# A change to a kernel

A Trainium2 kernel in raw Bass. Each change is traced through the code before it is run; then its result is given, and at the end why.

## The inputs

From the reference program:

~~~python
kernel_name = 'mk_adj_preln_d1_adj_r2_30c0c3'
_drawn_inputs = setup_inputs
def setup_inputs(seed: int=0):
    np.random.seed(seed)
    _w = jnp.asarray
    def _rec_inputs():
        import jax
        import jax.numpy as jnp
        _gk = jax.random.key(seed)
        x = -0.0002422 + 1 * jax.random.normal(jax.random.fold_in(_gk, 1), (8, 1024, 128), jnp.float32)
        _a = jax.random.bernoulli(jax.random.fold_in(_gk, 2), 0.00195312, (8, 1024, 1024))
        adj = _a.astype(jnp.int32)
        return (x, adj)
    x, adj = _rec_inputs()
    def _L0_gnn_setup():
        import jax, jax.numpy as jnp
        import numpy as np
        NEG_INF = -9000000000000000.0
        LEAKY_SLOPE = 0.2
        key = jax.random.key(seed)
        k1, k2, k3, k4, k5, k6 = jax.random.split(key, 6)
        B, N, D = (256, 200, 128)
        hidden = jax.random.normal(k1, (B, N, D), dtype=jnp.float32)
        adj = jax.random.randint(k2, (B, N, N), 0, 5, dtype=jnp.int32)
        a0 = jax.random.normal(k3, (D,), dtype=jnp.float32)
        a1 = jax.random.normal(k4, (D,), dtype=jnp.float32)
        a2 = jax.random.normal(k5, (D,), dtype=jnp.float32)
        a3 = jax.random.normal(k6, (D,), dtype=jnp.float32)
        return {'hidden': hidden, 'adj': adj, 'a0': a0, 'a1': a1, 'a2': a2, 'a3': a3}
    _L0_gnn_all = _L0_gnn_setup()
    _L0_gnn_in = {k: v for k, v in _L0_gnn_all.items() if k in ('a0', 'a1', 'a2', 'a3')}
    del _L0_gnn_all
    return {'x': x, 'adj': adj, 'L0_gnn_a0': _L0_gnn_in['a0'], 'L0_gnn_a1': _L0_gnn_in['a1'], 'L0_gnn_a2': _L0_gnn_in['a2'], 'L0_gnn_a3': _L0_gnn_in['a3']}
def setup_inputs(seed=0):
    import zlib
    import numpy as np
    out = dict(_drawn_inputs(seed))
    spreads = {}
    factors = {}
    for name, (base, spread) in spreads.items():
        noise = np.random.default_rng([zlib.crc32(name.encode()), seed]).standard_normal(out[name].shape)
        drawn = base * np.exp(spread * noise) if base else spread * noise
        out[name] = jnp.asarray(drawn.astype(out[name].dtype))
    for name, factor in factors.items():
        out[name] = (out[name] * factor).astype(out[name].dtype)
    return out
~~~

## The kernel

This version passes the check below. Parts that the changes do not touch are left out, as marked.

~~~python
from contextlib import ExitStack
import concourse.bass as bass
from concourse import mybir
F32 = mybir.dt.float32
F32R = mybir.dt.float32r
I32 = mybir.dt.int32
U32 = mybir.dt.uint32
I8 = mybir.dt.int8
ALU = mybir.AluOpType
ACT = mybir.ActivationFunctionType
AX_X = mybir.AxisListType.X
P = 128
SLOPE = 0.2
EPS = 1e-5
BIG = 2.0 ** 90
ZERO = 64
OTHER_BITS = 0x3E3E3E3E
TOP = 70.0
BOTTOM = 87.0
LEAST_PER_A = SLOPE * 128.0
SEED = 2.0 ** -106
LEAST_SUM = 2.0 ** -71
def build(nc, x, adj, a0, a1, a2, a3, out):
    B, N, D = x.shape
    T = N // P
    G = B * T
    assert D == P and N == 1024 and B == 8
    HALF = N // 2
    HT = T // 2
    RIGHT_LAG, LEFT_LAG, LAG = 10, 11, 12
    ADJ_SLOTS = 3
    W8_SLOTS = 16
    XS = 5
    HS = 4
    RS = 2
    PS = 3
    W = D + 2
    PER_BANK = 3
    BANKS = (range(0, 3), range(3, 6), range(6, 8))
    WARM_UP = 22
    KEEP_UP = 6
    LAST = G + LAG
    WIDTH = [N - P * t for t in range(T)]
    ORDER = (0, 1, 7, 2, 6, 3, 5, 4)
    OFFSET = {t: sum(WIDTH[o] for o in ORDER[:j]) for j, t in enumerate(ORDER)}
    UPPER = sum(WIDTH)
    PIECES = UPPER // HALF
    assert UPPER % HALF == 0
    CHUNKS = (PIECES + 1) // 2
    CHUNK_OF = (0, 1, 2, 3, 4, 3, 2, 1)
    def parts(k):
        lo, hi = k * HALF, (k + 1) * HALF
        return [(t, max(lo, OFFSET[t]) - OFFSET[t], min(hi, OFFSET[t] + WIDTH[t]) - OFFSET[t]) for t in ORDER
                if OFFSET[t] < hi and OFFSET[t] + WIDTH[t] > lo]
    def pieces(s):
        c, r = s // T, s % T
        return [c * PIECES + k for k in ((0, 1) if r == 0 else (r + 1,))]
    def lefts_to(n):
        return n // T * (T - 1) + n % T
    ACT_PACKS = (1, 7)
    def packs_to(g):
        on_act = sum(g // T + (g % T >= t) for t in ACT_PACKS)
        return g + 1 - on_act, on_act
    ctx = ExitStack()
    with ctx:
        def sb(name, shape, dt=F32):
            return ctx.enter_context(nc.sbuf_tensor(name, shape, dt))
        def ps(name, shape, dt=F32):
            return ctx.enter_context(nc.psum_tensor(name, shape, dt))
        def sem(name):
            return ctx.enter_context(nc.semaphore(name))
        ident = sb("ident", [P, P])
        tiny = sb("tiny", [P, P], F32R)
        neg_half = sb("neg_half", [P, T])
        a_col = sb("a_col", [P, 4])
# ... lines 76 to 79 left out
        wide = sb("wide", [P, P])
        x_sb = sb("x_sb", [P, XS, T, D])
        h_sb = sb("h_sb", [P, HS, T, W])
        hT_hi = sb("hT_hi", [P, 2, N], F32R)
        hT_lo = sb("hT_lo", [P, 2, N], F32R)
        haT_hi = sb("haT_hi", [P, 2, N], F32R)
# ... lines 86 to 100 left out
        top = sb("top", [P, 1])
        lowest = sb("lowest", [P, 1])
        e_shift = sb("e_shift", [P, B])
        neg_shift = sb("neg_shift", [P, B])
        pm = sb("pm", [P, PS, N])
        hs4 = sb("hs4", [P, 4, D + 1])
        hs2 = sb("hs2", [P, 2, D + 1])
        hs1 = sb("hs1", [P, W])
        hs_hi = sb("hs_hi", [P, W], F32R)
        hs_lo = sb("hs_lo", [P, W], F32R)
        agg_sb = sb("agg_sb", [P, T, W])
        inv = sb("inv", [P, B, T])
        in_doubt = sb("in_doubt", [P, B, T])
# ... lines 114 to 119 left out
        left = ps("left", [P, N])
        acc = ps("acc", [P, 3, HALF])
        turn = ps("turn", [P, HALF])
        FIRST_TURN = (turn[:, :], acc[:, 2])
# ... lines 124 to 144 left out
        hi_ready = sem("hi_ready")
# ... lines 146 to 148 left out
        spread = sem("spread")
# ... lines 150 to 156 left out
        top_ready = sem("top_ready")
# ... lines 158 to 162 left out
        codes_ready = sem("codes_ready")
        odd_ready = sem("odd_ready")
# ... lines 165 to 169 left out
        halved = sem("halved")
        summed = sem("summed")
# ... lines 172 to 214 left out
        def e_piece(k):
            at = k % PIECES * HALF
            return e_sb[:, k // PIECES % 3, at:at + HALF]
        def e_tile(g):
            at = OFFSET[g % T]
            return e_sb[:, g // T % 3, at:at + WIDTH[g % T]]
        def codes(n):
            return w_t[:, n % T // HT].bitcast(I8).rearrange("p (v e) -> p v e", e=4)[:, :, n % HT]
        def acc_block(i, n=D + 1):
            return acc[:, i // PER_BANK, i % PER_BANK * W:i % PER_BANK * W + n]
        def acc_rows(k, n):
            return acc[:, k, 0:n * W].rearrange("p (t w) -> p t w", w=W)[:, :, 0:D + 1]
        def pack_views(g):
            return (w8[:, g % W8_SLOTS].rearrange("p (q w e) -> p q e w", q=2, e=4),
                    adj_sb[:, g // 2 % ADJ_SLOTS, g % 2].rearrange("p (q e w) -> p q e w", q=2, e=4).bitcast(U32))
        def await_pack(eng, g):
            eng.wait_ge(adj_loaded[g // 2 % ADJ_SLOTS], 16 * (g // 2 // ADJ_SLOTS + 1))
            if g >= W8_SLOTS:
                eng.wait_ge(codes_turned, 4 * ((g - W8_SLOTS) // T) + 4)
        def stand_alone(eng):
            eng.sem_inc(waits_taken, 1)
        with nc.Block() as block:
            @block.sync
            def _(eng):
                def load_x(c):
                    if c >= XS:
                        eng.wait_ge(o_ready, 2 * (c - XS) + 2)
                    eng.dma_start(x_sb[:, c % XS], x_v[c]).then_inc(x_loaded[c % XS], 16)
                def load_adj(u):
                    if u >= ADJ_SLOTS:
                        by_pool, by_act = packs_to(2 * (u - ADJ_SLOTS) + 1)
                        eng.wait_ge(packed, by_pool)
                        if by_act:
                            eng.wait_ge(packed_by_act, by_act)
                    slot = u % ADJ_SLOTS
                    b, t = 2 * u // T, 2 * u % T
                    eng.dma_start(adj_sb[:, slot], adj_v[b, :, t:t + 2, :]).then_inc(adj_loaded[slot], 16)
                def store(b):
                    eng.wait_ge(o_ready, 2 * b + 2)
                    eng.dma_start(out_v[b], o_sb[:, :, :]).then_inc(stored, 16)
                eng.dma_start(x_sb[:, 0, 0:HT], x_v[0, :, 0:HT]).then_inc(first_x_loaded, 16)
                eng.dma_start(x_sb[:, 0, HT:T], x_v[0, :, HT:T]).then_inc(x_loaded[0], 16)
                for i, a in enumerate((a0, a1, a2, a3)):
                    eng.dma_start(a_col[:, i:i + 1], a.rearrange("(d o) -> d o", o=1)).then_inc(a_loaded, 16)
                load_x(1)
                load_adj(0)
                load_adj(1)
                load_x(2)
                load_adj(2)
                for s in range(-1, LAST):
                    if s % 2 and (s + 7) // 2 < G // 2:
                        load_adj((s + 7) // 2)
                    if s in (4, 10):
                        load_x(3 if s == 4 else 4)
                    if s >= 24 and s % T == 0 and s // T - 3 < B - 1:
                        b = s // T - 3
                        store(b)
                        if b + XS < B:
                            load_x(b + XS)
                for b in range((LAST - 1) // T - 2, B - 1):
                    store(b)
# ... lines 276 to 293 left out
            def _(eng):
                def pack(g):
                    await_pack(eng, g)
                    codes_of, adj_of = pack_views(g)
                    eng.tensor_scalar(codes_of, adj_of, 1.0, float(ZERO), ALU.mult, ALU.add).then_inc(packed, 1)
                def norm_factors(c, half, mv_sem, mom_sem, rstd_sem, shift_sem):
                    cols = slice(half * HT, (half + 1) * HT)
                    at = c % 2 if type(c) is int else 0
                    eng.wait_ge(mv_sem, c * T + (half + 1) * HT)
                    if type(c) is not int:
                        stand_alone(eng)
                    elif c >= 2:
                        eng.wait_ge(h_ready, (c - 2) * T + (half + 1) * HT)
                    eng.tensor_scalar(neg_mean[:, cols], mv[:, at, cols, 0], -1.0, 0.0, ALU.mult, ALU.add).then_inc(mom_sem, 1)
                    eng.tensor_scalar(var_eps[:, cols], mv[:, at, cols, 1], EPS, 1.0, ALU.add, ALU.mult).then_inc(mom_sem, 1)
                    eng.wait_ge(mom_sem, 4 * c + 2 * half + 2)
                    eng.tensor_tensor(rstd[:, at, cols], var_eps[:, cols], neg_half[:, cols], ALU.pow).then_inc(rstd_sem, 1)
                    eng.wait_ge(rstd_sem, 2 * c + half + 1)
                    eng.tensor_tensor(shift[:, at, cols], neg_mean[:, cols], rstd[:, at, cols], ALU.mult).then_inc(shift_sem, 1)
                def halve_rows(c):
                    rows = h_sb[:, c % HS]
                    eng.wait_ge(h_ready, (c + 1) * T)
                    eng.tensor_tensor(hs4[:, :, :], rows[:, 0:4, 0:D + 1], rows[:, 4:8, 0:D + 1], ALU.add).then_inc(halved, 1)
                def sum_rows(c):
                    eng.wait_ge(halved, 2 * c + 1)
                    eng.tensor_tensor(hs2[:, :, :], hs4[:, 0:2], hs4[:, 2:4], ALU.add).then_inc(halved, 1)
                    eng.wait_ge(halved, 2 * c + 2)
                    eng.tensor_tensor(hs1[:, 0:D + 1], hs2[:, 0], hs2[:, 1], ALU.add).then_inc(summed, 1)
                def round_sum(c):
                    eng.wait_ge(summed, c + 1)
                    if c:
                        eng.wait_ge(seeded, c)
                    eng.tensor_copy(hs_hi[:, :], hs1[:, :]).then_inc(rounded, 1)
                    eng.wait_ge(rounded, 2 * c + 1)
                    eng.tensor_tensor(hs_lo[:, :], hs1[:, :], hs_hi[:, :].bitcast(F32), ALU.subtract).then_inc(rounded, 1)
                def scale(b, half):
                    tiles = slice(half * HT, (half + 1) * HT)
                    if half == 0:
                        eng.wait_ge(inv_ready, b + 1)
                        if b:
                            eng.wait_ge(stored, 16 * b)
                    eng.tensor_tensor(o_sb[:, tiles], agg_sb[:, tiles, 0:D],
                                      inv[:, b, tiles].unsqueeze(2).to_broadcast([P, HT, D]), ALU.mult).then_inc(scaled, 1)
                def add_x(b, half):
                    tiles = slice(half * HT, (half + 1) * HT)
                    eng.wait_ge(scaled, 2 * b + half + 1)
                    eng.tensor_tensor(o_sb[:, tiles], o_sb[:, tiles], x_sb[:, b % XS, tiles], ALU.add).then_inc(o_ready, 1)
                eng.memset(ident[:, :], 0.0).then_inc(zeroed, 1)
                eng.memset(neg_half[:, :], -0.5).then_inc(zeroed, 1)
                eng.wait_ge(zeroed, 2)
# ... lines 344 to 346 left out
                eng.memset(tiny[:, :].bitcast(F32), SEED).then_inc(zeroed, 1)
                eng.memset(hs1[:, D + 1:W], 0.0).then_inc(zeroed, 1)
                for half in range(2):
                    norm_factors(0, half, mv_ready, moments_ready, rstd_ready, shift_ready)
# ... lines 351 to 353 left out
                for s in range(LAST):
                    r = s % T
                    if RIGHT_LAG <= s < G + RIGHT_LAG:
                        eng.wait_ge(right_done, s - RIGHT_LAG + 1)
                    if s + 2 < G and (s + 2) % T not in ACT_PACKS:
                        pack(s + 2)
                    b = (s - LAG) // T - 1
                    if r == 4 and 0 <= b < B - 1:
                        scale(b, 0)
                    if r == 5 and 0 <= b < B - 1:
                        scale(b, 1)
                    if r == 6 and 0 <= b < B - 1:
                        add_x(b, 0)
                    if r == 7 and 0 <= b < B - 1:
                        add_x(b, 1)
                    if r == 5 and s // T + 2 < B:
                        norm_factors(s // T + 2, 0, mv_ready, moments_ready, rstd_ready, shift_ready)
                    if r == 0 and s >= T and s // T + 1 < B:
                        norm_factors(s // T + 1, 1, mv_ready, moments_ready, rstd_ready, shift_ready)
                    if r == 1 and s // T < B:
                        halve_rows(s // T)
                    if r == 2 and s // T < B:
# ... lines 376 to 384 left out
            def _(eng):
                def turn_h(c, half):
                    eng.wait_ge(h_ready, c * T + (half + 1) * HT)
                    bank = turn
                    if c == 0:
                        bank = FIRST_TURN[half]
                    else:
                        eng.wait_ge(lo_ready, 2 * c + half)
                        if half == 0 and c >= 2:
                            eng.wait_ge(codes_ready, 4 * (c - 2) + 4)
                            eng.wait_ge(odd_ready, 4 * (c - 2) + 5)
                    for j in range(HT):
                        ins = eng.transpose(bank[:, j * P:(j + 1) * P], h_sb[:, c % HS, half * HT + j, 0:D], ident[:, :])
                    ins.then_inc(turned, 1)
                def spread_a():
                    eng.wait_ge(wide_ready, 1)
                    eng.transpose(left[:, 0:P], wide[:, :], ident[:, :]).then_inc(spread, 1)
                def spread_max(b):
                    eng.wait_ge(wide_ready, b + 2)
                    eng.wait_ge(codes_ready, 4 * b + 2)
                    eng.wait_ge(odd_ready, 4 * b + 3)
                    eng.transpose(turn[:, 0:P], wide[:, :], ident[:, :]).then_inc(spread, 1)
                def turn_codes(c, q, half):
                    tile = c * T + half * HT
                    by_pool, by_act = packs_to(tile + HT - 1)
                    eng.wait_ge(packed, by_pool)
                    eng.wait_ge(packed_by_act, by_act)
                    if half:
                        eng.wait_ge(codes_ready, 4 * c + 2 * q + 1)
                        eng.wait_ge(odd_ready, 4 * c + 2 * q + 2)
                    elif q:
                        eng.wait_ge(top_ready, c + 1)
                    else:
                        eng.wait_ge(lo_ready, min(2 * c + 4, 2 * B))
                        if c == B - 1:
                            eng.wait_ge(codes_ready, 4 * c)
                            eng.wait_ge(odd_ready, 4 * c + 1)
                    for i in range(HT):
                        ins = eng.transpose(turn[:, i * P:(i + 1) * P],
                                            w8[:, (tile + i) % W8_SLOTS, q * HALF:(q + 1) * HALF].bitcast(F32), ident[:, :])
                    ins.then_inc(codes_turned, 1)
                def score(i):
                    c, k = i // PIECES, i % PIECES
                    eng.wait_ge(lo_ready, 2 * c + (1 if k == 0 else 2))
                    if i >= 2:
                        eng.wait_ge(leaky_ready, i - 1)
                    at = 0
                    for t, lo, hi in parts(k):
                        rows = slice(t * P, (t + 1) * P)
                        cols = slice(t * P + lo, t * P + hi)
                        for n, (lhs, rhs) in enumerate(((haT_lo, hT_hi), (haT_hi, hT_lo), (haT_hi, hT_hi))):
                            ins = eng.matmul(scores[:, i % 2, at:at + hi - lo], lhs[:, c % 2, rows], rhs[:, c % 2, cols],
                                             start=(n == 0), stop=(n == 2))
                        at += hi - lo
                    ins.then_inc(scores_ready, 1)
                def turn_left(n):
                    b, t = n // T, n % T
                    eng.wait_ge(e_ready, CHUNKS * b + min(t, CHUNKS))
                    if n > 1:
                        eng.wait_ge(left_done, lefts_to(n) - 1)
                    else:
                        eng.wait_ge(room_ready, 1)
                    for i in range(t):
                        ins = eng.transpose(left[:, i * P:(i + 1) * P], e_tile(b * T + i)[:, (t - i) * P:(t - i + 1) * P],
                                            ident[:, :])
                    ins.then_inc(left_ready, 1)
                def add_seed(b):
                    eng.wait_ge(rounded, 2 * b + 2)
                    for k, tiles in enumerate(BANKS):
                        if b:
                            eng.wait_ge(evicted, 3 * (b - 1) + k + 1)
                        else:
                            eng.wait_ge(lo_ready, 2)
                        n = len(tiles)
                        for part, sums in enumerate((hs_lo, hs_hi)):
                            ins = eng.matmul(acc[:, k, 0:n * W], tiny[:, :], sums[:, :].unsqueeze(1).to_broadcast([P, n, W]),
                                             start=(part == 0), stop=False, skip_group_check=True)
                    ins.then_inc(seeded, 1)
                def add_block(n, i):
                    return eng.matmul(acc_block(i), pm[:, n % PS, i * P:(i + 1) * P], h_sb[:, n // T % HS, n % T, 0:D + 1],
                                      start=False, stop=(n % T == T - 1), skip_group_check=True)
                def await_products(n):
                    eng.wait_ge(right_done, n + 1)
                    if n % T:
                        eng.wait_ge(left_done, lefts_to(n))
                def aggregate(n):
                    await_products(n)
                    for i in range(T):
                        ins = add_block(n, i)
                        if n % T == T - 1 and i in (2, 5):
                            ins.then_inc(acc_ready, 1)
                    ins.then_inc(agg_done, 1)
                def aggregate_last():
                    await_products(G - 1)
                    for i in range(T):
                        add_block(G - 2, i)
                        ins = add_block(G - 1, i)
                        if i in (2, 5):
                            ins.then_inc(acc_ready, 1)
                    ins.then_inc(agg_done, 1)
# ... lines 485 to 488 left out
                    turn_h(0, half)
                for _ in range(KEEP_UP):
                    eng.matmul(acc[:, 0, 0:P], ident[:, :], ident[:, :], start=True, stop=True)
                eng.wait_ge(zeroed, 5)
                for s in range(LAST):
                    c, r = s // T, s % T
                    if r == 0 and 1 <= c <= B:
                        spread_max(c - 1)
                    if s < G:
                        for i in pieces(s):
                            score(i)
                    if s == 1:
                        spread_a()
                    if LEFT_LAG <= s < G + LEFT_LAG and (s - LEFT_LAG) % T:
                        turn_left(s - LEFT_LAG)
                    if s >= LAG and (s - LAG) % T == 0:
                        add_seed((s - LAG) // T)
                    if LAG <= s < LAST - 2:
                        aggregate(s - LAG)
                    elif s == LAST - 1:
                        aggregate_last()
                    if r in (1, 2) and 1 <= c <= B:
                        turn_codes(c - 1, 1, r - 1)
                    if r in (3, 4) and c + 1 < B:
                        turn_h(c + 1, r - 3)
                    if r in (5, 6) and c < B:
                        turn_codes(c, 0, r - 5)
                eng.wait_ge(lane_ready, 1)
                eng.transpose(turn[0:1, 0:P], lane[:, :], ident[:, :]).then_inc(lanes_turned, 1)
                eng.wait_ge(flag_ready, 1)
                with eng.If(eng.value_load(flag[0:1, 0:1]) != 0):
                    eng.sem_inc(g_agg_ready, 1)
                    with eng.Fori(0, B) as b:
# ... lines 522 to 529 left out
                        for t in range(T):
                            eng.wait_ge(g_lo_ready, b * 2 + 3)
                            eng.wait_ge(g_rows_lo, b * T + t + 1)
                            stand_alone(eng)
                            eng.transpose(turn[:, 0:P], h_sb[:, 0, t, 0:D], ident[:, :]).then_inc(g_rows_turned, 1)
                            eng.wait_ge(g_rows_lo, b * T + t + 2)
                            stand_alone(eng)
# ... lines 537 to 559 left out
            def _(eng):
                def normalise(c, tiles):
                    for t in tiles:
                        if t % HT == 0:
                            eng.wait_ge(shift_ready, 2 * c + t // HT + 1)
                        if c >= HS:
                            eng.wait_ge(agg_done, (c - HS) * T + t + 1)
                        nc.scalar.activation(h_sb[:, c % HS, t, 0:D], x_sb[:, c % XS, t], ACT.Relu, bias=shift[:, c % 2, t:t + 1],
                                             scale=rstd[:, c % 2, t:t + 1]).then_inc(h_ready, 1)
                def round_hT(c, half, bank):
                    cols = slice(half * HALF, (half + 1) * HALF)
                    eng.wait_ge(turned, c * 2 + half + 1)
                    nc.scalar.copy(hT_hi[:, c % 2, cols], bank)
                    nc.scalar.activation(haT_hi[:, c % 2, cols], bank, ACT.Copy, scale=a_col[:, 0:1]).then_inc(hi_ready, 1)
                def below_zero(i):
                    eng.wait_ge(scores_ready, i + 1)
                    if i >= RS:
                        eng.wait_ge(leaky_ready, i - RS + 1)
                    nc.scalar.activation(below[:, i % RS], scores[:, i % 2], ACT.Relu, scale=SLOPE - 1.0).then_inc(below_ready, 1)
                def exponential(b, chunk):
                    lo, hi = chunk * N, min((chunk + 1) * N, UPPER)
                    eng.wait_ge(neg_shift_ready, b + 1)
                    nc.scalar.activation(e_sb[:, b % 3, lo:hi], e_sb[:, b % 3, lo:hi], ACT.Exp,
                                         bias=neg_shift[:, b:b + 1]).then_inc(e_ready, 1)
                def keep_codes(c, q, half):
                    eng.wait_ge(codes_turned, 4 * c + 2 * q + half + 1)
                    if c:
                        n = (c - 1) * T + q * HT + HT - 1
                        eng.wait_ge(right_done, n + 1)
                        eng.wait_ge(left_done, lefts_to(n))
                    nc.scalar.copy(w_t[:, q, half * HALF:(half + 1) * HALF], turn[:, :]).then_inc(codes_ready, 1)
                def pack(g):
                    await_pack(eng, g)
                    codes_of, adj_of = pack_views(g)
                    nc.scalar.activation(codes_of, adj_of, ACT.Copy, bias=float(ZERO)).then_inc(packed_by_act, 1)
                def evict(b):
                    if b:
                        eng.wait_ge(scaled, 2 * b)
                    for k, tiles in enumerate(BANKS):
                        if k < 2:
                            eng.wait_ge(acc_ready, 2 * b + k + 1)
                        else:
                            eng.wait_ge(agg_done, (b + 1) * T)
                        n = len(tiles)
                        nc.scalar.copy(agg_sb[:, tiles[0]:tiles[0] + n, 0:D + 1], acc_rows(k, n)).then_inc(evicted, 1)
                eng.preload_act_table(ACT.Exp)
                normalise(0, range(T))
                eng.wait_ge(a_loaded, 64)
                for half in range(2):
                    round_hT(0, half, FIRST_TURN[half])
                pack(1)
                for s in range(LAST):
                    c, r = s // T, s % T
                    if s < G:
                        for i in pieces(s):
                            below_zero(i)
                    if s < 3:
                        normalise(1, ((0, 1, 2), (3, 4, 5), (6, 7))[s])
                    if r in (4, 5) and c + 1 < B:
                        round_hT(c + 1, r - 4, turn[:, :])
                    if r < CHUNKS and 1 <= c <= B:
                        exponential(c - 1, r)
                    if s + 2 < G and (s + 2) % T in ACT_PACKS:
                        pack(s + 2)
                    if r in (6, 7) and c + 2 < B:
                        normalise(c + 2, (2 * r - 12, 2 * r - 11))
                    if r in (1, 2) and 1 <= c and c + 1 < B:
                        normalise(c + 1, (2 * r + 2, 2 * r + 3))
                    if r in (2, 3) and 1 <= c <= B:
                        keep_codes(c - 1, 1, r - 2)
                    if r in (6, 7) and c < B:
                        keep_codes(c, 0, r - 6)
                    b = (s - LAG) // T
                    if r == 3 and 0 <= b < B - 1 and s >= LAG + T - 1:
                        evict(b)
                eng.wait_ge(flag_ready, 1)
                with eng.If(eng.value_load(flag[0:1, 0:1]) != 0):
                    with eng.Fori(0, B) as b:
                        for half in range(2):
                            eng.wait_ge(g_shift_ready, b * 2 + half + 1)
                            eng.wait_ge(g_agg_ready, b * T + 1)
                            stand_alone(eng)
                            for t in range(half * HT, (half + 1) * HT):
                                nc.scalar.activation(h_sb[:, 0, t, 0:D], x_sb[:, 0, t], ACT.Relu, bias=shift[:, 0, t:t + 1],
                                                     scale=rstd[:, 0, t:t + 1]).then_inc(g_h_ready, 1)
                        for half in range(2):
                            cols = slice(half * HALF, (half + 1) * HALF)
                            eng.wait_ge(g_turned, b * 2 + half + 1)
                            stand_alone(eng)
                            nc.scalar.copy(hT_hi[:, 0, cols], turn[:, :]).then_inc(g_hi_ready, 1)
                        for t in range(T):
                            eng.wait_ge(g_rows_turned, b * T + t + 1)
# ... lines 652 to 661 left out
                            for j in range(2):
                                eng.wait_ge(g_pT_ready, (b * T + t) * 2 + j + 1)
                                stand_alone(eng)
                                nc.scalar.copy(g_probT[:, j * HALF:(j + 1) * HALF], acc[:, j]).then_inc(g_probT_ready, 1)
            @block.vector
            def _(eng):
                def statistics(c, tiles):
                    for t in tiles:
                        eng.bn_stats(stats[:, t], x_sb[:, c % XS, t]).then_inc(stats_ready, 1)
                    eng.wait_ge(stats_ready, c * T + tiles[-1] + 1)
                    if c >= 2:
                        eng.wait_ge(moments_ready, 4 * (c - 2) + 2 * (tiles[-1] // HT) + 2)
                    for t in tiles:
                        eng.bn_aggr(mv[:, c % 2, t], stats[:, t]).then_inc(mv_ready, 1)
                def split_hT(c, half, bank):
                    cols = slice(half * HALF, (half + 1) * HALF)
                    eng.wait_ge(hi_ready, c * 2 + half + 1)
                    eng.tensor_tensor(hT_lo[:, c % 2, cols], bank, hT_hi[:, c % 2, cols].bitcast(F32), ALU.subtract)
                    eng.scalar_tensor_tensor(haT_lo[:, c % 2, cols], bank, a_col[:, 0:1], haT_hi[:, c % 2, cols].bitcast(F32),
                                             op0=ALU.mult, op1=ALU.subtract).then_inc(lo_ready, 1)
                def leaky_scores(i):
                    b, k = i // PIECES, i % PIECES
                    if b >= 3 and k == 0:
                        eng.wait_ge(left_ready, lefts_to((b - 3) * T + T - 1))
                    eng.wait_ge(below_ready, i + 1)
                    eng.tensor_tensor_reduce(e_piece(i), scores[:, i % 2], below[:, i % RS], 1.0, -3.0e38, ALU.add, ALU.max,
                                             row_max[:, b % 2, k:k + 1]).then_inc(leaky_ready, 1)
                def batch_max(b):
                    eng.wait_ge(leaky_ready, (b + 1) * PIECES)
                    eng.tensor_reduce(lane_max[:, :], row_max[:, b % 2], AX_X, ALU.max).then_inc(lane_max_ready, 1)
                    eng.wait_ge(lane_max_ready, b + 1)
                    eng.wait_ge(spread, b + 1)
                    eng.tensor_copy(wide[:, :], lane_max[:, 0:1].to_broadcast([P, P])).then_inc(wide_ready, 1)
                def batch_shift(b):
                    eng.wait_ge(spread, b + 2)
                    eng.tensor_reduce(top[:, :], turn[:, 0:P], AX_X, ALU.max).then_inc(top_ready, 1)
                    eng.wait_ge(top_ready, b + 1)
                    eng.wait_ge(room_ready, 3)
                    eng.tensor_scalar(e_shift[:, b:b + 1], top[:, :], -TOP, lowest[:, 0:1], ALU.add, ALU.max).then_inc(e_shift_ready, 1)
                    eng.wait_ge(e_shift_ready, b + 1)
                    eng.tensor_scalar(neg_shift[:, b:b + 1], e_shift[:, b:b + 1], -1.0, None, ALU.mult).then_inc(neg_shift_ready, 1)
                def find_room():
                    eng.wait_ge(spread, 1)
                    eng.tensor_reduce(largest_a[:, :], left[:, 0:P], AX_X, ALU.max).then_inc(room_ready, 1)
                    eng.wait_ge(room_ready, 1)
                    eng.tensor_scalar(room[:, :], largest_a[:, :], -LEAST_PER_A, BOTTOM, ALU.mult, ALU.add).then_inc(room_ready, 1)
                    eng.wait_ge(room_ready, 2)
                    eng.tensor_scalar(lowest[:, :], room[:, :], 0.0, None, ALU.min).then_inc(room_ready, 1)
                def right_part(n):
                    b, t = n // T, n % T
                    eng.wait_ge(e_ready, CHUNKS * b + CHUNK_OF[t] + 1)
                    eng.wait_ge(codes_ready, 4 * b + 2 * (t // HT) + 2)
                    if n >= PS:
                        eng.wait_ge(agg_done, n - PS + 1)
                    eng.scalar_tensor_tensor(pm[:, n % PS, t * P:N], codes(n)[:, t * P:N], float(ZERO), e_tile(n),
                                             op0=ALU.subtract, op1=ALU.mult).then_inc(right_done, 1)
                def left_part(n):
                    t = n % T
                    eng.wait_ge(left_ready, lefts_to(n))
                    eng.scalar_tensor_tensor(pm[:, n % PS, 0:t * P], codes(n)[:, 0:t * P], float(ZERO), left[:, 0:t * P],
                                             op0=ALU.subtract, op1=ALU.mult).then_inc(left_done, 1)
                def look(c, q, half):
                    i = 4 * c + 2 * q + half
                    eng.wait_ge(codes_ready, i + 1)
                    eng.wait_ge(odd_ready, i + 1)
                    eng.scalar_tensor_tensor(odd[:, :], turn[:, :].bitcast(I32), OTHER_BITS, odd[:, :],
                                             op0=ALU.bitwise_and, op1=ALU.bitwise_or).then_inc(odd_ready, 1)
                def invert(b):
                    eng.wait_ge(evicted, 3 * b + 3)
                    eng.reciprocal(inv[:, b], agg_sb[:, :, D]).then_inc(inv_ready, 1)
                def finish_last():
                    b = B - 1
                    eng.wait_ge(stored, 16 * b)
                    for k, tiles in enumerate(BANKS):
# ... lines 736 to 742 left out
                        for t in tiles:
                            eng.scalar_tensor_tensor(o_sb[:, t], acc_block(t, D), inv[:, b, t:t + 1], x_sb[:, b % XS, t],
                                                     op0=ALU.mult, op1=ALU.add).then_inc(o_ready, 1)
                def decide():
                    eng.wait_ge(odd_ready, 4 * B + 1)
                    eng.tensor_reduce(lanes[:, 0:1], odd[:, :], AX_X, ALU.max).then_inc(lanes_ready, 1)
                    eng.wait_ge(e_shift_ready, B)
                    eng.tensor_reduce(top[:, :], e_shift[:, :], AX_X, ALU.max).then_inc(top_ready, 1)
                    eng.wait_ge(top_ready, B + 1)
                    eng.tensor_scalar(lanes[:, 1:2], top[:, :], room[:, 0:1], None, ALU.subtract).then_inc(lanes_ready, 1)
                def decide_sums():
                    eng.wait_ge(inv_ready, B + 2)
# ... lines 755 to 759 left out
                    eng.tensor_reduce(lanes[:, 2:3], in_doubt[:, :, :].rearrange("p b t -> p (b t)"), AX_X,
                                      ALU.max).then_inc(lanes_ready, 1)
                    eng.wait_ge(lanes_ready, 3)
                    eng.tensor_reduce(lane[:, :], lanes[:, :], AX_X, ALU.max).then_inc(lane_ready, 1)
                    eng.wait_ge(lanes_turned, 1)
                    eng.tensor_reduce(all_lanes[:, :], turn[0:1, 0:P], AX_X, ALU.max).then_inc(all_lanes_ready, 1)
                    eng.wait_ge(all_lanes_ready, 1)
                    eng.tensor_scalar(flag[:, :], all_lanes[:, :], 0.0, None, ALU.is_gt).then_inc(flag_ready, 1)
# ... lines 768 to 771 left out
                for half in range(2):
                    statistics(1, range(half * HT, (half + 1) * HT))
                eng.memset(odd[:, :], 0).then_inc(odd_ready, 1)
                eng.wait_ge(a_loaded, 64)
                eng.scalar_tensor_tensor(abs_a[:, :], a_col[:, 0:1], -1.0, a_col[:, 0:1],
                                         op0=ALU.mult, op1=ALU.max).then_inc(abs_ready, 1)
                eng.tensor_scalar(neg_a[:, :], a_col[:, :], -1.0, None, ALU.mult)
                eng.wait_ge(abs_ready, 1)
                eng.tensor_copy(wide[:, :], abs_a[:, 0:1].to_broadcast([P, P])).then_inc(wide_ready, 1)
                for half in range(2):
                    split_hT(0, half, FIRST_TURN[half])
                for s in range(LAST):
                    c, r = s // T, s % T
                    if RIGHT_LAG <= s < G + RIGHT_LAG:
                        right_part(s - RIGHT_LAG)
                    if r == 0 and 1 <= c <= B:
                        batch_shift(c - 1)
                    if s < G:
                        for i in pieces(s):
                            leaky_scores(i)
                    if LEFT_LAG <= s < G + LEFT_LAG and (s - LEFT_LAG) % T:
                        left_part(s - LEFT_LAG)
                    if s == 2:
                        find_room()
                    if r == 7 and c < B:
                        batch_max(c)
                    if r in (2, 3) and 1 <= c <= B:
                        look(c - 1, 1, r - 2)
                    if r in (6, 7) and c < B:
                        look(c, 0, r - 6)
                    if r in (4, 5) and c + 1 < B:
                        split_hT(c + 1, r - 4, turn[:, :])
                    if r == 3 and c + 2 < B:
                        eng.wait_ge(x_loaded[(c + 2) % XS], 16 * ((c + 2) // XS + 1))
                        statistics(c + 2, range(0, 4))
                    if r in (6, 7) and c + 2 < B:
                        statistics(c + 2, range(2 * r - 8, 2 * r - 6))
                    if r == 4 and s >= LAG + T:
                        invert((s - LAG) // T - 1)
                    if s == G + 6:
                        decide()
                finish_last()
                decide_sums()
                eng.wait_ge(flag_ready, 1)
                with eng.If(eng.value_load(flag[0:1, 0:1]) != 0):
# ... lines 817 to 822 left out
                    with eng.Fori(0, B) as b:
# ... lines 824 to 838 left out
                        for t in range(T):
# ... lines 840 to 850 left out
                            for a in range(4):
# ... lines 852 to 859 left out
                                stand_alone(eng)
                            eng.tensor_reduce(g_neg_max[:, t:t + 1], g_masked, AX_X, ALU.min).then_inc(g_least_ready, 1)
                            eng.wait_ge(g_least_ready, b * T + t + 1)
                            stand_alone(eng)
# ... lines 864 to 876 left out
                            eng.scalar_tensor_tensor(o_sb[:, t], acc[:, 2, 0:D], g_inv_sum[:, t:t + 1],
                                                     x_sb[:, 0, t], op0=ALU.mult, op1=ALU.add).then_inc(g_o_ready, 1)
_INS = ["x", "adj", "L0_gnn_a0", "L0_gnn_a1", "L0_gnn_a2", "L0_gnn_a3"]
def kernel(**inputs):
# ... lines 881 to 885 left out
    for name in _INS:
        a = np.ascontiguousarray(inputs[name])
        arrays[f"in_{name}"] = a
        args.append(nc.dram_tensor(f"in_{name}", a.shape, mybir.dt.from_np(a.dtype), kind="ExternalInput").ap())
    shape = inputs["x"].shape
    args.append(nc.dram_tensor("out", shape, F32, kind="ExternalOutput").ap())
# ... lines 892 to 895 left out
~~~

## The check

Each version is built for the chip and then run in the instruction-level simulator with its race detector on. The run must end, and the outputs must be finite and agree with the reference within bounds. A version can fail by a data race, a semaphore race, a deadlock, NaN or inf, wrong values, a read of memory that it has not written, or a refusal by the build. The simulator fills memory that was never written with NaN and refuses most reads of bytes that still belong to an earlier tile. The race detector takes semaphore waits and drains, with what follows from them, as order. Queue order serves between TensorE's matmuls and transposes, except in the row-tile case below; on another engine it does not order a compute instruction's write after an earlier compute instruction's read, whatever the distance. It also counts as data races, when nothing orders them, two engines on one PSUM bank and 32-partition quadrant, reads included; two matmuls from different row tiles of one tiling mode into one bank and quadrant; and two Pool instructions in which different Q7 cores both read or both write the same 16 partitions, the cores being counted from each operand's start partition. A wait on an engine's compute instruction covers its earlier compute instructions. Most reads of SBUF or PSUM bytes last written under another tensor's name are refused, padding included.

## Change 1, to the kernel above

~~~diff
--- before.py
+++ after.py
@@ -30,7 +30,7 @@
     RIGHT_LAG, LEFT_LAG, LAG = 10, 11, 12
     ADJ_SLOTS = 3
     W8_SLOTS = 16
-    XS = 5
+    XS = 6
     HS = 4
     RS = 2
     PS = 3
@@ -104,7 +104,6 @@
         neg_shift = sb("neg_shift", [P, B])
         pm = sb("pm", [P, PS, N])
         hs4 = sb("hs4", [P, 4, D + 1])
-        hs2 = sb("hs2", [P, 2, D + 1])
         hs1 = sb("hs1", [P, W])
         hs_hi = sb("hs_hi", [P, W], F32R)
         hs_lo = sb("hs_lo", [P, W], F32R)
@@ -264,8 +263,8 @@
                 for s in range(-1, LAST):
                     if s % 2 and (s + 7) // 2 < G // 2:
                         load_adj((s + 7) // 2)
-                    if s in (4, 10):
-                        load_x(3 if s == 4 else 4)
+                    if s in (4, 10, 14):
+                        load_x({4: 3, 10: 4, 14: 5}[s])
                     if s >= 24 and s % T == 0 and s // T - 3 < B - 1:
                         b = s // T - 3
                         store(b)
@@ -313,12 +312,14 @@
                 def halve_rows(c):
                     rows = h_sb[:, c % HS]
                     eng.wait_ge(h_ready, (c + 1) * T)
+                    if c:
+                        eng.wait_ge(summed, c)
                     eng.tensor_tensor(hs4[:, :, :], rows[:, 0:4, 0:D + 1], rows[:, 4:8, 0:D + 1], ALU.add).then_inc(halved, 1)
                 def sum_rows(c):
                     eng.wait_ge(halved, 2 * c + 1)
-                    eng.tensor_tensor(hs2[:, :, :], hs4[:, 0:2], hs4[:, 2:4], ALU.add).then_inc(halved, 1)
+                    eng.tensor_tensor(hs4[:, 0:2], hs4[:, 0:2], hs4[:, 2:4], ALU.add).then_inc(halved, 1)
                     eng.wait_ge(halved, 2 * c + 2)
-                    eng.tensor_tensor(hs1[:, 0:D + 1], hs2[:, 0], hs2[:, 1], ALU.add).then_inc(summed, 1)
+                    eng.tensor_tensor(hs1[:, 0:D + 1], hs4[:, 0], hs4[:, 1], ALU.add).then_inc(summed, 1)
                 def round_sum(c):
                     eng.wait_ge(summed, c + 1)
                     if c:
@@ -358,15 +359,13 @@
                     if s + 2 < G and (s + 2) % T not in ACT_PACKS:
                         pack(s + 2)
                     b = (s - LAG) // T - 1
-                    if r == 4 and 0 <= b < B - 1:
-                        scale(b, 0)
                     if r == 5 and 0 <= b < B - 1:
-                        scale(b, 1)
-                    if r == 6 and 0 <= b < B - 1:
-                        add_x(b, 0)
+                        for half in range(2):
+                            scale(b, half)
                     if r == 7 and 0 <= b < B - 1:
-                        add_x(b, 1)
-                    if r == 5 and s // T + 2 < B:
+                        for half in range(2):
+                            add_x(b, half)
+                    if r == 4 and s // T + 2 < B:
                         norm_factors(s // T + 2, 0, mv_ready, moments_ready, rstd_ready, shift_ready)
                     if r == 0 and s >= T and s // T + 1 < B:
                         norm_factors(s // T + 1, 1, mv_ready, moments_ready, rstd_ready, shift_ready)
@@ -401,9 +400,7 @@
                     eng.transpose(left[:, 0:P], wide[:, :], ident[:, :]).then_inc(spread, 1)
                 def spread_max(b):
                     eng.wait_ge(wide_ready, b + 2)
-                    eng.wait_ge(codes_ready, 4 * b + 2)
-                    eng.wait_ge(odd_ready, 4 * b + 3)
-                    eng.transpose(turn[:, 0:P], wide[:, :], ident[:, :]).then_inc(spread, 1)
+                    eng.transpose(left[:, N - P:N], wide[:, :], ident[:, :]).then_inc(spread, 1)
                 def turn_codes(c, q, half):
                     tile = c * T + half * HT
                     by_pool, by_act = packs_to(tile + HT - 1)
@@ -413,7 +410,8 @@
                         eng.wait_ge(codes_ready, 4 * c + 2 * q + 1)
                         eng.wait_ge(odd_ready, 4 * c + 2 * q + 2)
                     elif q:
-                        eng.wait_ge(top_ready, c + 1)
+                        eng.wait_ge(codes_ready, 4 * c + 2)
+                        eng.wait_ge(odd_ready, 4 * c + 3)
                     else:
                         eng.wait_ge(lo_ready, min(2 * c + 4, 2 * B))
                         if c == B - 1:
@@ -444,6 +442,7 @@
                         eng.wait_ge(left_done, lefts_to(n) - 1)
                     else:
                         eng.wait_ge(room_ready, 1)
+                        eng.wait_ge(top_ready, 1)
                     for i in range(t):
                         ins = eng.transpose(left[:, i * P:(i + 1) * P], e_tile(b * T + i)[:, (t - i) * P:(t - i + 1) * P],
                                             ident[:, :])
@@ -492,8 +491,6 @@
                 eng.wait_ge(zeroed, 5)
                 for s in range(LAST):
                     c, r = s // T, s % T
-                    if r == 0 and 1 <= c <= B:
-                        spread_max(c - 1)
                     if s < G:
                         for i in pieces(s):
                             score(i)
@@ -501,18 +498,20 @@
                         spread_a()
                     if LEFT_LAG <= s < G + LEFT_LAG and (s - LEFT_LAG) % T:
                         turn_left(s - LEFT_LAG)
+                    if r == 0 and 1 <= c <= B:
+                        spread_max(c - 1)
                     if s >= LAG and (s - LAG) % T == 0:
                         add_seed((s - LAG) // T)
                     if LAG <= s < LAST - 2:
                         aggregate(s - LAG)
                     elif s == LAST - 1:
                         aggregate_last()
-                    if r in (1, 2) and 1 <= c <= B:
-                        turn_codes(c - 1, 1, r - 1)
-                    if r in (3, 4) and c + 1 < B:
-                        turn_h(c + 1, r - 3)
-                    if r in (5, 6) and c < B:
-                        turn_codes(c, 0, r - 5)
+                    if r in (2, 3) and 1 <= c <= B:
+                        turn_codes(c - 1, 1, r - 2)
+                    if r in (4, 5) and c + 1 < B:
+                        turn_h(c + 1, r - 4)
+                    if r in (6, 7) and c < B:
+                        turn_codes(c, 0, r - 6)
                 eng.wait_ge(lane_ready, 1)
                 eng.transpose(turn[0:1, 0:P], lane[:, :], ident[:, :]).then_inc(lanes_turned, 1)
                 eng.wait_ge(flag_ready, 1)
@@ -569,8 +568,10 @@
                 def round_hT(c, half, bank):
                     cols = slice(half * HALF, (half + 1) * HALF)
                     eng.wait_ge(turned, c * 2 + half + 1)
-                    nc.scalar.copy(hT_hi[:, c % 2, cols], bank)
-                    nc.scalar.activation(haT_hi[:, c % 2, cols], bank, ACT.Copy, scale=a_col[:, 0:1]).then_inc(hi_ready, 1)
+                    nc.scalar.copy(hT_hi[:, c % 2, cols], bank).then_inc(hi_ready, 1)
+                    eng.wait_ge(hi_ready, c * 4 + 2 * half + 1)
+                    nc.scalar.activation(haT_hi[:, c % 2, cols], hT_hi[:, c % 2, cols].bitcast(F32), ACT.Copy,
+                                         scale=a_col[:, 0:1]).then_inc(hi_ready, 1)
                 def below_zero(i):
                     eng.wait_ge(scores_ready, i + 1)
                     if i >= RS:
@@ -610,28 +611,30 @@
                 pack(1)
                 for s in range(LAST):
                     c, r = s // T, s % T
+                    b = (s - LAG) // T - 1
+                    if r == 4 and 0 <= b < B - 1:
+                        evict(b)
+                    if r in (3, 4) and 1 <= c <= B:
+                        keep_codes(c - 1, 1, r - 3)
+                    if r == 7 and c < B:
+                        keep_codes(c, 0, 0)
+                    if r == 0 and 1 <= c <= B:
+                        keep_codes(c - 1, 0, 1)
                     if s < G:
                         for i in pieces(s):
                             below_zero(i)
+                    if r in (5, 6) and c + 1 < B:
+                        round_hT(c + 1, r - 5, turn[:, :])
                     if s < 3:
                         normalise(1, ((0, 1, 2), (3, 4, 5), (6, 7))[s])
-                    if r in (4, 5) and c + 1 < B:
-                        round_hT(c + 1, r - 4, turn[:, :])
                     if r < CHUNKS and 1 <= c <= B:
                         exponential(c - 1, r)
                     if s + 2 < G and (s + 2) % T in ACT_PACKS:
                         pack(s + 2)
                     if r in (6, 7) and c + 2 < B:
                         normalise(c + 2, (2 * r - 12, 2 * r - 11))
-                    if r in (1, 2) and 1 <= c and c + 1 < B:
-                        normalise(c + 1, (2 * r + 2, 2 * r + 3))
-                    if r in (2, 3) and 1 <= c <= B:
-                        keep_codes(c - 1, 1, r - 2)
-                    if r in (6, 7) and c < B:
-                        keep_codes(c, 0, r - 6)
-                    b = (s - LAG) // T
-                    if r == 3 and 0 <= b < B - 1 and s >= LAG + T - 1:
-                        evict(b)
+                    if r in (2, 3) and 1 <= c and c + 1 < B:
+                        normalise(c + 1, (2 * r, 2 * r + 1))
                 eng.wait_ge(flag_ready, 1)
                 with eng.If(eng.value_load(flag[0:1, 0:1]) != 0):
                     with eng.Fori(0, B) as b:
@@ -675,8 +678,9 @@
                         eng.bn_aggr(mv[:, c % 2, t], stats[:, t]).then_inc(mv_ready, 1)
                 def split_hT(c, half, bank):
                     cols = slice(half * HALF, (half + 1) * HALF)
-                    eng.wait_ge(hi_ready, c * 2 + half + 1)
+                    eng.wait_ge(hi_ready, c * 4 + 2 * half + 1)
                     eng.tensor_tensor(hT_lo[:, c % 2, cols], bank, hT_hi[:, c % 2, cols].bitcast(F32), ALU.subtract)
+                    eng.wait_ge(hi_ready, c * 4 + 2 * half + 2)
                     eng.scalar_tensor_tensor(haT_lo[:, c % 2, cols], bank, a_col[:, 0:1], haT_hi[:, c % 2, cols].bitcast(F32),
                                              op0=ALU.mult, op1=ALU.subtract).then_inc(lo_ready, 1)
                 def leaky_scores(i):
@@ -694,7 +698,7 @@
                     eng.tensor_copy(wide[:, :], lane_max[:, 0:1].to_broadcast([P, P])).then_inc(wide_ready, 1)
                 def batch_shift(b):
                     eng.wait_ge(spread, b + 2)
-                    eng.tensor_reduce(top[:, :], turn[:, 0:P], AX_X, ALU.max).then_inc(top_ready, 1)
+                    eng.tensor_reduce(top[:, :], left[:, N - P:N], AX_X, ALU.max).then_inc(top_ready, 1)
                     eng.wait_ge(top_ready, b + 1)
                     eng.wait_ge(room_ready, 3)
                     eng.tensor_scalar(e_shift[:, b:b + 1], top[:, :], -TOP, lowest[:, 0:1], ALU.add, ALU.max).then_inc(e_shift_ready, 1)
@@ -784,28 +788,31 @@
                     c, r = s // T, s % T
                     if RIGHT_LAG <= s < G + RIGHT_LAG:
                         right_part(s - RIGHT_LAG)
+                    if s < G:
+                        leaky_scores(pieces(s)[0])
                     if r == 0 and 1 <= c <= B:
                         batch_shift(c - 1)
-                    if s < G:
-                        for i in pieces(s):
-                            leaky_scores(i)
+                    if s < G and r == 0:
+                        leaky_scores(pieces(s)[1])
+                    if r in (3, 4) and 1 <= c <= B:
+                        look(c - 1, 1, r - 3)
+                    if r == 7 and c < B:
+                        look(c, 0, 0)
+                    if r == 0 and 1 <= c <= B:
+                        look(c - 1, 0, 1)
+                    if r in (5, 6) and c + 1 < B:
+                        split_hT(c + 1, r - 5, turn[:, :])
                     if LEFT_LAG <= s < G + LEFT_LAG and (s - LEFT_LAG) % T:
                         left_part(s - LEFT_LAG)
                     if s == 2:
                         find_room()
                     if r == 7 and c < B:
                         batch_max(c)
-                    if r in (2, 3) and 1 <= c <= B:
-                        look(c - 1, 1, r - 2)
-                    if r in (6, 7) and c < B:
-                        look(c, 0, r - 6)
-                    if r in (4, 5) and c + 1 < B:
-                        split_hT(c + 1, r - 4, turn[:, :])
-                    if r == 3 and c + 2 < B:
+                    if r == 1 and c + 2 < B:
                         eng.wait_ge(x_loaded[(c + 2) % XS], 16 * ((c + 2) // XS + 1))
                         statistics(c + 2, range(0, 4))
-                    if r in (6, 7) and c + 2 < B:
-                        statistics(c + 2, range(2 * r - 8, 2 * r - 6))
+                    if r == 2 and c + 2 < B:
+                        statistics(c + 2, range(4, 8))
                     if r == 4 and s >= LAG + T:
                         invert((s - LAG) // T - 1)
                     if s == G + 6:
~~~

### Trace

1. The diff, hunk by hunk.
 - `XS` 5→6: x_sb slots and the x_loaded index.
 - `hs2` is removed.
 - Sync issues `load_x(5)` at s=14.
 - Pool: `halve_rows` waits on summed; `sum_rows` adds in place in hs4; scale, add_x and norm_factors move.
 - PE: `spread_max` writes `left[:, N-P:N]` and goes after turn_left; `turn_codes` q=1 takes the codes/odd waits; turn_left(1) waits top_ready; turn_codes and turn_h move one step later.
 - ACT: `round_hT` increments hi_ready twice and reads hT_hi; evict, keep_codes, round_hT and normalise move.
 - DVE: `split_hT` counts, batch_shift source, and the order of leaky_scores, batch_shift, look, split and statistics.

2. Space, in bytes per partition. x_sb 24576, h_sb 16640, four hT/haT buffers 32768, e_sb 3·4608·4=55296, w8 16384, adj_sb 24576, below 4096, w_t 8192, odd 2048, pm 12288, hs4 2064, three hs rows 1560, agg_sb 4160, o_sb 4096, inv and in_doubt 512, ident/tiny/wide/neg_half/a_col 1584. The sum is 210840. Small statistics and flag buffers add about 700, giving about 211540. The Trainium skill's SBUF page leaves about 208 KiB, 212992. Growth is 4096−1032=3064. Some declarations are left out, so guard-path buffers of their own could matter; the printed names fit.

3. x slots. Does any load overwrite live rows? Batches 0..5 take slots 0..5 with no reuse. `load_x(6)` at sync s=24 waits o_ready 2, both add_x(0) increments, Pool s=23. `load_x(7)` waits 4. DVE statistics(6) at s=33 waits `x_loaded[0]` at 32: 16 from the first load's second half, 16 from this one. statistics(5) at s=25 uses slot 5, loaded at sync s=14 after load_adj(10), whose packs to 15 finish at step 13. statistics(3) at s=9 and (4) at s=17 follow loads at sync 4 and 10. finish_last reads slot 7%6=1. These match.

4. hs4. `sum_rows` first add reads rows 0:2 and 2:4 and writes 0:2 at the same addresses, elementwise. The second waits halved 2c+2. halve_rows(1) at s=9 waits summed≥1, so the hs1 add has read hs4. For c=7 it waits 7. hs1 rewriting follows `halved >= 2c+1`, a later Pool instruction than round_sum(c-1) if that sits in its batch; the call lines are left out and unchanged.

5. Pool moves. norm_factors(2,0) runs at s=4, after statistics(2,0:4) at DVE s=1; (2,1) at s=8 after s=2; (3,0) at s=12. moments counts 4c+2half+2 stay in sequence. Could neg_mean be rewritten while shift still reads it? shift(c-1,0) and its successor are eight steps apart, with sum_rows waiting on halved between, a later Pool instruction. scale(0) at s=21 waits inv_ready 1 from DVE s=20; add_x waits scaled 1 and 2. The o_sb rewrite still waits stored.

6. hi_ready. Batch 0: half 0 copies to 1, activation to 2; half 1 to 3 and 4. split waits 1,2 then 3,4. For c=7, half 1: 31 and 32. ACT waits its own 4c+2half+1 before reading hT_hi, so the same-engine read is ordered. DVE reads turn only after the ACT copy has completed, and the second ACT instruction reads SBUF only, so no PSUM bank is shared. The new haT_hi is the rounding of a rounded product, but haT_lo subtracts that very value from bank·a, so the pair still carries the product. Values hold.

7. Bank 1 of left (columns 512..1023). At s=16, PE turn_left(5) writes columns 0..639, then spread_max(1) writes 896..1023. Can DVE left_part(5) read bank 1 while spread_max writes? In DVE order batch_shift(1), waiting `spread >= 3`, precedes left_part(5), so it cannot. Was left_part(4) still reading? turn_left(5) waited lefts_to(5)−1=4, which covers it. The columns are disjoint, since t reaches at most 7, 896 columns.

8. After spread_max: turn_left(6) at s=17 waits left_done 5, left_part(5), queued after batch_shift's reads. At s=8 no turn_left has run; spread_max(0) uses bank 1 while find_room read bank 0. turn_left(1) at s=12 waits top_ready 1, ending the batch_shift(0) read. At s=64, n=53 has t=5 and the s=16 pattern repeats.

9. Does that order deadlock? PE s=16 scores pieces 18 and 19, waiting leaky 17 and 18, from DVE s≤15. turn_left(5) needs e_ready 5, from exponential(0,4) at ACT s=12, and left_part(4) at DVE s=15. spread_max needs wide_ready 3, DVE s=15. DVE at s=16 reaches batch_shift after one leaky; nothing ahead waits for it. The second piece's leaky comes after.

10. The turn bank, batch 0: turn_h(1) at s=4,5; turn_codes(0,0,·) at 6,7; (0,1,·) at 10,11; turn_h(2) at 12,13. (0,0,0) waits lo_ready 4. (0,0,1) waits codes 1, odd 2. (0,1,0) waits codes 2, odd 3, the new lines. (0,1,1) waits 3,4. turn_h(2,0) waits 4,5. (7,0,0) at s=62 waits codes 28, odd 29. Each write follows the ACT and DVE reads. ACT keep_codes at 7,8,11,12 and DVE look at the same steps keep the counts monotonic; (7,1,1) is at s=68, before decide at 70.

11. keep_codes now starts the ACT step, behind only evict where that runs. At s=8c+3 it needs left_part(8c−9), DVE s=8c+2; at 8c+7 it needs left_part(8c−5), DVE s=8c+6. Both precede it. right_part(8b) at s=8b+10 needs codes 4b+2, made at 8b+8; t=4 at 8b+14 needs 4b+4, made at 8b+12. pack(16) at s=14 needs codes_turned 4, from PE s=11.

12. evict(0) at ACT s=20 needs aggregate(7), PE s=19. add_seed(1) at PE s=20 waits evicted 1,2,3 bank by bank; evict waits nothing from PE s=20. invert(0) ends DVE s=20. For b=6, evict is at s=68, scale at 69, add_x at 71, all below LAST=76.

13. normalise(2) tiles 0..3 run at s=6,7 and 4..7 at s=10,11, before turn_h(2,1) at s=13 and halve_rows(2) at s=17. Reused h_sb slot: normalise(4,0) at s=22 waits agg_done 1. stats reuse at s=1 follows the abs_ready wait, which covers bn_aggr(1); later reuse follows batch_max's own leaky wait.

14. Weighing: no fault follows. The riskiest new access is spread_max into left's second bank; turn_left's left_done wait ahead of it and batch_shift's place before left_part close it. What remains is the SBUF margin over undisplayed buffers. The forecast is a pass.

Verdict before the run: it passes the check (chance of passing: 84 in 100).

### Result

The version passed the check.

## Why change 1 passed

A near version failed with a data race:

~~~text
PsumBankConflict: PSUM bank conflict (core 0): DVE READ(turn) and the earlier Activation READ(turn) both use PSUM bank 7, partitions 0-31, and nothing orders them: the earlier instruction is Activation instruction #10 and engine DVE is only synchronized with Activation instructions through #9.
Prior Instruction I-3290 : ACT Activation out=[dt.float32r@haT_hi_set:[[2048, 128], [1, 512]]] in=[dt.float32@turn_set:[[512, 128], [1, 512]], 0, dt.float32@a_col_set:[[4, 128], [1, 1]], 0] func=ActivationFunctionType.Copy  update:S[hi_ready]++1
[cut]
~~~

From that version to this one:

~~~diff
--- before.py
+++ after.py
@@ -570,5 +570,7 @@
                     eng.wait_ge(turned, c * 2 + half + 1)
                     nc.scalar.copy(hT_hi[:, c % 2, cols], bank).then_inc(hi_ready, 1)
-                    nc.scalar.activation(haT_hi[:, c % 2, cols], bank, ACT.Copy, scale=a_col[:, 0:1]).then_inc(hi_ready, 1)
+                    eng.wait_ge(hi_ready, c * 4 + 2 * half + 1)
+                    nc.scalar.activation(haT_hi[:, c % 2, cols], hT_hi[:, c % 2, cols].bitcast(F32), ACT.Copy,
+                                         scale=a_col[:, 0:1]).then_inc(hi_ready, 1)
                 def below_zero(i):
                     eng.wait_ge(scores_ready, i + 1)
~~~

The easiest place to break was `round_hT` and `split_hT`. ACT now increments `hi_ready` after its first instruction. DVE waits only for `c * 4 + 2 * half + 1` and then reads `bank`, which is `turn` in every trip but the second half of batch 0 (there `acc[:, 2]`). In the original kernel one increment followed both ACT reads, so DVE could not start beside either.

In the near version the second ACT instruction still read `bank`. The message says so: the Activation with `func=ActivationFunctionType.Copy`, input `turn_set`, output `haT_hi_set`, is Activation instruction #10, while DVE is synchronized only through #9, likely the copy (eight `normalise` activations come first). The conflict is on bank 7, partitions 0-31.

The passing version takes that input from `hT_hi[:, c % 2, cols].bitcast(F32)`, after ACT waits for its own copy. DVE's wait now covers the last ACT read of the bank. The value also holds, since `haT_lo` subtracts the actual `haT_hi` from `bank` times `a_col`.

The deciding rule is that two engines may not touch one PSUM bank and quadrant unordered, reads included. The message states it, and the Trainium skill's PSUM page agrees, with ScalarE and VectorE reads measured as colliding.

On a chip. No chip run of this version is shown, and a pass in the simulator leaves that open.

The trace in hindsight. The forecast was right. Step 6 decided it: DVE starts after the ACT copy, and "the second ACT instruction reads SBUF only". The near version shows exactly that danger. The `hi_ready` counts, the 210840-byte sum and the growth of 3064 recount. Step 2 left space open because some declarations are not printed; the pass settles that the build fits them. Step 4 relied on unprinted call lines for `round_sum`, and step 5 likewise for where `sum_rows` runs; the pass settles both for the simulator only.

To carry over. When a change signals another engine after the first of two instructions that read a PSUM bank, check that the second no longer touches that bank, since two unordered reads of one bank and quadrant also conflict.
